# Gated similarity attention followed by grouped top-k mixture-of-experts feed-forward layer

A Trainium2 kernel in raw Bass, and a series of changes to it. Each change is traced through the code, then its result is given.

The kernel normalises four batches of 256 tokens, projects the context to `kv`, forms similarities, normalises them, takes a softmax and adds the gated result to `x`. The feed-forward part runs 18 weight slices (two shared, sixteen routed) over two halves of 512 tokens, which makes 36 steps with two alternating buffers chosen by `par`. The tensor engine multiplies into eight PSUM banks that several stages share, the scalar engine makes high parts, `Exp` and `Silu`, GPSIMD makes the low parts of the weights and the reciprocal roots, and the vector engine does statistics, routing and products. Routing weights go through the DRAM tensor `weight_rows` and return one row at a time, broadcast into `w_row`. Counting semaphores order the engines: an engine waits for a count that stands behind the write of its operand, or behind the last read of its buffer, where another engine made it.

## The inputs

The reference program's inputs, by name, type and shape:

~~~text
x: float32 [4, 256, 256]
ctx_512: float32 [4, 256, 64]
g_xattn: float32 [1]
g_ffn: float32 [1]
L0_xattn_W_k: float32 [64, 64]
L0_xattn_b_k: float32 [64]
L0_xattn_ln_gamma: float32 [256]
L0_xattn_ln_beta: float32 [256]
L0_ffn_gate_weight: float32 [16, 256]
L0_ffn_e_score_correction_bias: float32 [16]
L0_ffn_gate_w: float32 [16, 128, 256]
L0_ffn_up_w: float32 [16, 128, 256]
L0_ffn_down_w: float32 [16, 256, 128]
L0_ffn_sh_gate_w: float32 [256, 256]
L0_ffn_sh_up_w: float32 [256, 256]
L0_ffn_sh_down_w: float32 [256, 256]
~~~

## The kernel

This version passes the check below.

~~~python
from contextlib import ExitStack
import concourse.bass as bass
from concourse import mybir
F32 = mybir.dt.float32
F32R = mybir.dt.float32r
ALU = mybir.AluOpType
ACT = mybir.ActivationFunctionType
AX = mybir.AxisListType
P = 128
B, S, D = 4, 256, 256
CD = 64
E, FE = 16, 128
FS = 256
GROUPS, TOPK_GROUPS, TOPK = 4, 2, 4
ROUTED_SCALE = 2.5
NT = B * S // P
HALF = 4
HTOK = HALF * P
C = D // P
NSH = FS // P
NF = NSH + E
WCOL = 2 * C * P + D
GU = 2 * C * P
SIM_SCALE = float(D) ** -0.5
LN_EPS, SIM_EPS = 1e-5, 1e-6
PEN = float(2.0 ** 127)
OUT_OF_GROUP = -PEN / 2
WEIGHTED_LAST = (NSH, NSH + 1)
SPLIT_ON_VECTOR = (5, 13)
V_GAMMA, V_BETA, V_BIAS, V_GATES = 0, S, 2 * S, 2 * S + E
VROW = 2 * S + E + 2
def build(nc, x, ctxw, vecs, route_w, w_packed, out):
    x_v = x.rearrange("(t p) d -> p t d", p=P)
    out_v = out.rearrange("(t p) d -> p t d", p=P)
    w_v = w_packed.rearrange("n p c -> p n c")
    weight_rows = nc.dram_tensor("weight_rows", (2 * E, HTOK), F32, kind="Internal").ap()
    with ExitStack() as ctx:
        def sb(name, shape, dt=F32):
            return ctx.enter_context(nc.sbuf_tensor(name, shape, dt))
        def sem(name):
            return ctx.enter_context(nc.semaphore(name))
        bank = [ctx.enter_context(nc.psum_tensor(f"bank{i}", [P, 512], F32)) for i in range(8)]
        gate_ps, up_ps = bank[0:2], bank[2:4]
        acc_ps = [bank[4:6], bank[6:8]]
        kv_ps, kvT_ps = bank[4], bank[5]
        lnT_ps = [bank[0], bank[1], bank[6], bank[7]]
        qT_ps = [bank[2], bank[3], bank[6], bank[7]]
        sim_ps = [bank[0], bank[1], bank[6], bank[7]]
        hT_ps = [bank[2], bank[3], bank[6], bank[7]]
        logitT_ps, logit_ps = [bank[4], bank[6]], [bank[5], bank[7]]
        fin_ps = [bank[4:6], bank[0:2]]
        ident = sb("ident", [P, P])
        fold = sb("fold", [2 * E, E])
        before = sb("before", [P, GROUPS, GROUPS])
        zeros = sb("zeros", [P, HTOK], F32R)
        half_neg = sb("half_neg", [P, 2])
        vec = sb("vec", [P, VROW])
        gamma, beta = vec[:, V_GAMMA:V_GAMMA + S], vec[:, V_BETA:V_BETA + S]
        gates = sb("gates", [P, 2])
        cw = sb("cw", [CD + 1, B * S + CD])
        gw = sb("gw", [P, C, E])
        gw_parts = sb("gw_parts", [P, C, 2 * E], F32R)
        kv = sb("kv", [P, NT, CD])
        kvT = sb("kvT", [CD, B * S])
        xs = sb("xs", [P, NT, D])
        ln = sb("ln", [P, NT, D])
        lnT = sb("lnT", [P, B, C, S])
        qT = sb("qT", [CD, B, S])
        centred = sb("centred", [P, NT, S])
        logit = sb("logit", [P, NT, S])
        prob = sb("prob", [P, NT, S])
        x1 = sb("x1", [P, NT, D])
        hid = sb("hid", [P, NT, D])
        hT_hi = sb("hT_hi", [P, 2, C, HTOK], F32R)
        hT_lo = sb("hT_lo", [P, 2, C, HTOK], F32R)
        stats = sb("stats", [P, 3, NT, 6])
        meanvar = sb("meanvar", [P, 3, NT, 2])
        var_eps = sb("var_eps", [P, 3, NT])
        rstd = sb("rstd", [P, 3, NT])
        sim_rstd = sb("sim_rstd", [P, NT])
        neg_max = sb("neg_max", [P, NT])
        exp_sum = sb("exp_sum", [P, NT])
        exp_rec = sb("exp_rec", [P, NT])
        attn_scale = sb("attn_scale", [P, NT])
        logitT = sb("logitT", [2 * E, 2, HTOK])
        inv_score = sb("inv_score", [P, 2, HALF, E])
        score = sb("score", [P, NT, E])
        choice = sb("choice", [P, HALF, E])
        pairs = sb("pairs", [P, HALF * GROUPS, 6])
        gscore = sb("gscore", [P, HALF, GROUPS])
        beats = sb("beats", [P, HALF, GROUPS * GROUPS])
        ties = sb("ties", [P, HALF, GROUPS * GROUPS])
        rank = sb("rank", [P, HALF * GROUPS])
        masked = sb("masked", [P, HALF, E])
        top8 = sb("top8", [P, HALF, 8])
        replaced = sb("replaced", [P, HALF, E])
        picked = sb("picked", [P, HALF, E])
        pick_w = sb("pick_w", [P, HALF, E])
        w_sum = sb("w_sum", [P, HALF])
        w_rec = sb("w_rec", [P, HALF])
        w_tok = sb("w_tok", [P, 2, E, HALF])
        w_blk = sb("w_blk", [P, 2, E * HALF])
        w_raw = sb("w_raw", [P, NF, WCOL])
        w_hi, w_lo = sb("w_hi", [P, 2, WCOL], F32R), sb("w_lo", [P, 2, WCOL], F32R)
        w_row = sb("w_row", [P, 2, HTOK])
        silu_g = sb("silu_g", [P, 2, HTOK])
        weighted = sb("weighted", [P, 2, HTOK])
        act_f = sb("act_f", [P, 2, HTOK])
        act_hi, act_lo = sb("act_hi", [P, 2, HTOK], F32R), sb("act_lo", [P, 2, HTOK], F32R)
        ffnT = sb("ffnT", [P, 2, C, HTOK])
        x_in = [sem(f"x_in{b}") for b in range(B)]
        ctxw_in, vec_in, gw_in = sem("ctxw_in"), sem("vec_in"), sem("gw_in")
        w_in = [sem(f"w_in{i}") for i in range(2)]
        row_in = [sem(f"row_in{i}") for i in range(2)]
        rows_out, out_done = sem("rows_out"), sem("out_done")
        ident_ready, consts_ready = sem("ident_ready"), sem("consts_ready")
        gates_ready, zeros_ready, warm_done = sem("gates_ready"), sem("zeros_ready"), sem("warm_done")
        kv_done, kvT_done = sem("kv_done"), sem("kvT_done")
        kv_ready, kvT_ready = sem("kv_ready"), sem("kvT_ready")
        dve_order = sem("dve_order")
        var_ready, rstd_ready = sem("var_ready"), sem("rstd_ready")
        def per_batch(name):
            return [sem(f"{name}{b}") for b in range(B)]
        ln_ready, lnT_done, lnT_ready = per_batch("ln_ready"), per_batch("lnT_done"), per_batch("lnT_ready")
        qT_done, qT_ready = per_batch("qT_done"), per_batch("qT_ready")
        sim_done, sim_read = per_batch("sim_done"), per_batch("sim_read")
        max_ready, exp_ready = per_batch("max_ready"), per_batch("exp_ready")
        hid_ready, hT_done = per_batch("hid_ready"), per_batch("hT_done")
        hThi_ready, hTlo_ready = per_batch("hThi_ready"), per_batch("hTlo_ready")
        gwhi_ready, gwlo_ready = sem("gwhi_ready"), sem("gwlo_ready")
        logitT_done, logitT_ready = sem("logitT_done"), sem("logitT_ready")
        logit_done, score_ready, blk_ready = sem("logit_done"), sem("score_ready"), sem("blk_ready")
        hi_gu, hi_d = sem("hi_gu"), sem("hi_d")
        lo_gu, lo_d = sem("lo_gu"), sem("lo_d")
        gate_done, up_done, down_done = sem("gate_done"), sem("up_done"), sem("down_done")
        silu_done, weighted_done = sem("silu_done"), sem("weighted_done")
        act_done, acthi_done, actlo_done = sem("act_done"), sem("acthi_done"), sem("actlo_done")
        ffn0_ready, ffn1_ready = sem("ffn0_ready"), sem("ffn1_ready")
        fin_done, res_ready = sem("fin_done"), sem("res_ready")
        block = ctx.enter_context(nc.Block())
        def tiles(b):
            return (2 * b, 2 * b + 1)
        def each_step(eng, step, between):
            def straight(first, last):
                for k in range(first, last):
                    step(k, k % 2, k)
                    for piece in between.get(k, ()):
                        piece()
            def loop(first, last):
                with eng.Fori(first // 2, last // 2) as j:
                    for s in range(2):
                        step(2 * j + s, s, first)
            straight(0, NF + 2)
            loop(NF + 2, 2 * NF - 2)
            straight(2 * NF - 2, 2 * NF)
        @block.sync
        def _(sp):
            def load_slice(n, par):
                sp.dma_start(w_raw[:, bass.ds(n, 1), :], w_v[:, bass.ds(n, 1), :]).then_inc(w_in[par], 16)
            def load_row(row, par):
                sp.dma_start(w_row[:, par, :], weight_rows[bass.ds(row, 1), :].partition_broadcast(P)
                             .rearrange("p o t -> p (o t)")).then_inc(row_in[par], 16)
            def write_rows(h):
                sp.wait_ge(blk_ready, h + 1)
                rows = weight_rows[h * E:(h + 1) * E, :].rearrange("(c n) (t q k) -> c q (n t) k", c=2, q=4, k=32)
                for c in range(2):
                    sp.dma_start(rows[c], w_blk[:, h, 32 * c:32 * c + 32]).then_inc(rows_out, 16)
                sp.wait_ge(rows_out, 32 * (h + 1))
            for b in range(B):
                sp.dma_start(xs[:, 2 * b:2 * b + 2, :], x_v[:, 2 * b:2 * b + 2, :]).then_inc(x_in[b], 16)
            ahead = 8
            for n in range(ahead):
                if n >= 2:
                    sp.wait_ge(w_in[n % 2], 16 * (n // 2))
                load_slice(n, n % 2)
            write_rows(0)
            load_row(0, 0)
            load_row(1, 1)
            with sp.Fori(ahead // 2, NF // 2) as j:
                for s in range(2):
                    sp.wait_ge(w_in[s], 16 * j)
                    load_slice(2 * j + s, s)
                    sp.wait_ge(act_done, 2 * j + (s + 1 - ahead + NSH))
                    load_row(2 * j + (s + 2 - ahead), s)
            with sp.Fori(NF // 2, NF // 2 + (ahead - 4) // 2) as j:
                for s in range(2):
                    sp.wait_ge(act_done, 2 * j + (s + 1 - ahead + NSH))
                    load_row(2 * j + (s + 2 - ahead), s)
            write_rows(1)
            with sp.Fori(E // 2, E) as j:
                for s in range(2):
                    sp.wait_ge(act_done, 2 * j + (s - 1 + 2 * NSH))
                    load_row(2 * j + s, s)
            for b in range(B):
                sp.wait_ge(res_ready, b + 1)
                sp.dma_start(out_v[:, 2 * b:2 * b + 2, :], x1[:, 2 * b:2 * b + 2, :]).then_inc(out_done, 16)
            sp.wait_ge(out_done, 16 * B)
        @block.gpsimd
        def _(pool):
            nc.gpsimd.memset(half_neg[:], -0.5).then_inc(consts_ready, 1)
            nc.gpsimd.memset(ident[:], 0.0).then_inc(ident_ready, 1)
            pool.wait_ge(ident_ready, 1)
            nc.gpsimd.affine_select(out=ident[:], in_=ident[:], compare_op=ALU.not_equal, fill=1.0,
                                    base=0, pattern=[[-1, P]], channel_multiplier=1).then_inc(ident_ready, 1)
            nc.gpsimd.memset(before[:], 0.0).then_inc(consts_ready, 1)
            pool.wait_ge(consts_ready, 2)
            for g in range(GROUPS):
                nc.gpsimd.memset(before[:, g, g:g + 1], 0.5 - TOPK_GROUPS).then_inc(consts_ready, 1)
                if g >= 1:
                    nc.gpsimd.memset(before[:, g, 0:g], 1.0).then_inc(consts_ready, 1)
            roots = [0]
            def root(layer, b):
                roots[0] += 1
                pool.wait_ge(var_ready, roots[0])
                t = slice(2 * b, 2 * b + 2)
                nc.gpsimd.tensor_tensor(rstd[:, layer, t], var_eps[:, layer, t], half_neg[:], ALU.pow)\
                  .then_inc(rstd_ready, 1)
            def low(k, n, par, cols, high, done):
                pool.wait_ge(high, k + 1)
                nc.gpsimd.tensor_tensor(w_lo[:, par, cols], w_raw[:, bass.ds(n, 1), cols].rearrange("p o c -> p (o c)"),
                                        w_hi[:, par, cols].bitcast(F32), ALU.subtract).then_inc(done, 1)
            def low_gu(k, n, par):
                low(k, n, par, slice(0, GU), hi_gu, lo_gu)
            def low_d(k, n, par):
                low(k, n, par, slice(GU, WCOL), hi_d, lo_d)
            def step(k, par, first):
                base = 0 if first + 2 < NF else NF
                if first + 2 < 2 * NF:
                    low_gu(k + 2, k + (2 - base), par)
                base = 0 if first + 1 < NF else NF
                if first + 1 < 2 * NF:
                    low_d(k + 1, k + (1 - base), 1 - par)
            for b in range(B):
                root(0, b)
            pool.wait_ge(gwhi_ready, 1)
            nc.gpsimd.tensor_tensor(gw_parts[:, :, E:2 * E], gw[:], gw_parts[:, :, 0:E].bitcast(F32), ALU.subtract)\
              .then_inc(gwlo_ready, 1)
            root(1, 0)
            root(1, 1)
            low_gu(0, 0, 0)
            low_d(0, 0, 0)
            root(2, 0)
            root(2, 1)
            low_gu(1, 1, 1)
            root(1, 2)
            each_step(pool, step, {1: [lambda: root(1, 3)], 6: [lambda: root(2, 2)], 8: [lambda: root(2, 3)]})
        @block.scalar
        def _(act):
            act.dma_start(cw[:], ctxw).then_inc(ctxw_in, 16)
            act.dma_start(vec[:], vecs.partition_broadcast(P).rearrange("p o v -> p (o v)")).then_inc(vec_in, 16)
            act.dma_start(gw[:], route_w.rearrange("(c p) e -> p c e", p=P)).then_inc(gw_in, 16)
            def high(n, par, cols, done):
                nc.scalar.copy(w_hi[:, par, cols], w_raw[:, bass.ds(n, 1), cols].rearrange("p o c -> p (o c)"))\
                  .then_inc(done, 1)
            def high_gu(k, n, par, landed, free=True):
                if landed is not None:
                    act.wait_ge(w_in[par], landed)
                if free:
                    act.wait_ge(up_done, k - 1)
                high(n, par, slice(0, GU), hi_gu)
            def high_d(k, n, par, free=True):
                if free:
                    act.wait_ge(down_done, k - 1)
                high(n, par, slice(GU, WCOL), hi_d)
            def kvT_copy(h):
                act.wait_ge(kvT_done, h + 1)
                nc.scalar.copy(kvT[:, h * HTOK:(h + 1) * HTOK], kvT_ps[0:CD, :]).then_inc(kvT_ready, 1)
            def kv_copy(h):
                act.wait_ge(kv_done, h + 1)
                nc.scalar.copy(kv[:, HALF * h:HALF * h + HALF, :].rearrange("p t d -> p (t d)"),
                               kv_ps[:, 0:HALF * CD]).then_inc(kv_ready, 1)
            def ln_copy(b):
                act.wait_ge(lnT_done[b], 1)
                nc.scalar.copy(lnT[:, b, :, :].rearrange("p c t -> p (c t)"), lnT_ps[b][:, :])\
                  .then_inc(lnT_ready[b], 1)
            def q_copy(b):
                act.wait_ge(qT_done[b], 1)
                nc.scalar.copy(qT[:, b, :], qT_ps[b][0:CD, 0:S]).then_inc(qT_ready[b], 1)
            def softmax_exp(b):
                act.wait_ge(max_ready[b], 1)
                for t in tiles(b):
                    nc.scalar.activation(prob[:, t, :], logit[:, t, :], ACT.Exp, bias=neg_max[:, t:t + 1],
                                         accum_out=exp_sum[:, t:t + 1]).then_inc(exp_ready[b], 1)
            def hidden_high(b):
                act.wait_ge(hT_done[b], 1)
                nc.scalar.copy(hT_hi[:, b // 2, :, b % 2 * S:(b % 2 + 1) * S],
                               hT_ps[b][:, :].rearrange("p (c t) -> p c t", c=C)).then_inc(hThi_ready[b], 1)
            def logitT_copy(h):
                act.wait_ge(logitT_done, h + 1)
                nc.scalar.copy(logitT[:, h, :], logitT_ps[h][0:2 * E, :]).then_inc(logitT_ready, 1)
            def logit_exp(h):
                act.wait_ge(logit_done, h + 1)
                nc.scalar.activation(inv_score[:, h, :, :], logit_ps[h][:, 0:HALF * E].rearrange("p (t e) -> p t e", e=E),
                                     ACT.Exp, scale=-1.0).then_inc(score_ready, 1)
            def step(k, par, first):
                split_here = k not in SPLIT_ON_VECTOR if first < NF else True
                act.wait_ge(gate_done, k + 1)
                if first >= 2:
                    act.wait_ge(act_done, k - 1)
                nc.scalar.activation(silu_g[:, par, :], gate_ps[par][:, :], ACT.Silu).then_inc(silu_done, 1)
                base = 0 if first + 2 < NF else NF
                if first + 2 < 2 * NF:
                    high_gu(k + 2, k + (2 - base), par, None if base else 8 * (k + (2 - par)) + 16)
                if split_here:
                    act.wait_ge(act_done, k + 1)
                    if first >= 2:
                        act.wait_ge(down_done, k - 1)
                    nc.scalar.copy(act_hi[:, par, :], act_f[:, par, :]).then_inc(acthi_done, 1)
                else:
                    table_change[k]()
                base = 0 if first + 1 < NF else NF
                if first + 1 < 2 * NF:
                    high_d(k + 1, k + (1 - base), 1 - par, first >= 1)
            def ffn_copy(h):
                act.wait_ge(down_done, NF * (h + 1))
                nc.scalar.copy(ffnT[:, h, 0, :], acc_ps[h][0][:, :]).then_inc(ffn0_ready, 1)
            table_change = {5: lambda: (softmax_exp(2), softmax_exp(3)), 13: lambda: logit_exp(1)}
            act.wait_ge(vec_in, 16)
            nc.scalar.activation(gates[:], vec[:, V_GATES:V_GATES + 2], ACT.Tanh).then_inc(gates_ready, 1)
            act.wait_ge(gw_in, 16)
            nc.scalar.copy(gw_parts[:, :, 0:E], gw[:]).then_inc(gwhi_ready, 1)
            kv_copy(0)
            kvT_copy(0)
            ln_copy(0)
            ln_copy(1)
            q_copy(0)
            q_copy(1)
            kv_copy(1)
            kvT_copy(1)
            high_gu(0, 0, 0, 16, False)
            ln_copy(2)
            ln_copy(3)
            q_copy(2)
            q_copy(3)
            softmax_exp(0)
            high_d(0, 0, 0, False)
            high_gu(1, 1, 1, 16, False)
            softmax_exp(1)
            hidden_high(0)
            hidden_high(1)
            logitT_copy(0)
            logit_exp(0)
            each_step(act, step, {
                10: [lambda: hidden_high(2)],
                11: [lambda: hidden_high(3)],
                12: [lambda: logitT_copy(1)],
                NF: [lambda: ffn_copy(0)],
            })
            ffn_copy(1)
        @block.vector
        def _(dve):
            order = [0]
            def link(ins):
                order[0] += 1
                ins.then_inc(dve_order, 1)
                dve.wait_ge(dve_order, order[0])
            def mean_var(layer, b, source, scale2, eps):
                for t in tiles(b):
                    ins = nc.vector.bn_stats(stats[:, layer, t, :], source(t))
                link(ins)
                for t in tiles(b):
                    ins = nc.vector.bn_aggr(meanvar[:, layer, t, :], stats[:, layer, t, :])
                link(ins)
                ts = slice(2 * b, 2 * b + 2)
                nc.vector.tensor_scalar(var_eps[:, layer, ts], meanvar[:, layer, ts, 1], scale2, eps,
                                        ALU.mult, ALU.add).then_inc(var_ready, 1)
            def normalise(layer, b, n_root, source, dst, ready):
                dve.wait_ge(rstd_ready, n_root)
                for t in tiles(b):
                    nc.vector.tensor_scalar(dst[:, t, :], source[:, t, :], meanvar[:, layer, t, 0:1],
                                            rstd[:, layer, t:t + 1], ALU.subtract, ALU.mult).then_inc(ready[b], 1)
            def x_stats(b):
                dve.wait_ge(x_in[b], 16)
                mean_var(0, b, lambda t: xs[:, t, :], 1.0, LN_EPS)
            def sim_of(b, t):
                return sim_ps[b][:, (t % 2) * S:(t % 2 + 1) * S]
            def sim_stats(b):
                dve.wait_ge(sim_done[b], 1)
                mean_var(1, b, lambda t: sim_of(b, t), SIM_SCALE ** 2, SIM_EPS)
            def sim_centre(b):
                for t in tiles(b):
                    nc.vector.scalar_tensor_tensor(centred[:, t, :], sim_of(b, t), meanvar[:, 1, t, 0:1], gamma,
                                                   ALU.subtract, ALU.mult).then_inc(sim_read[b], 1)
            def sim_logits(b, n_root):
                ts = slice(2 * b, 2 * b + 2)
                dve.wait_ge(rstd_ready, n_root)
                link(nc.vector.tensor_scalar(sim_rstd[:, ts], rstd[:, 1, ts], SIM_SCALE, None, ALU.mult))
                dve.wait_ge(sim_read[b], 2)
                for t in tiles(b):
                    ins = nc.vector.scalar_tensor_tensor(logit[:, t, :], centred[:, t, :], sim_rstd[:, t:t + 1],
                                                         beta, ALU.mult, ALU.add)
                link(ins)
                nc.vector.tensor_reduce(neg_max[:, ts], logit[:, ts, :], AX.X, ALU.max, negate=True)\
                  .then_inc(max_ready[b], 1)
            def residual(b):
                ts = slice(2 * b, 2 * b + 2)
                dve.wait_ge(exp_ready[b], 2)
                link(nc.vector.reciprocal(exp_rec[:, ts], exp_sum[:, ts]))
                link(nc.vector.tensor_scalar(attn_scale[:, ts], exp_rec[:, ts], gates[:, 0:1], None, ALU.mult))
                for t in tiles(b):
                    ins = nc.vector.scalar_tensor_tensor(x1[:, t, :], prob[:, t, :], attn_scale[:, t:t + 1],
                                                         xs[:, t, :], ALU.mult, ALU.add)
                link(ins)
            def x1_stats(b):
                mean_var(2, b, lambda t: x1[:, t, :], 1.0, LN_EPS)
            def hidden_low(b):
                dve.wait_ge(hThi_ready[b], 1)
                cols = slice(b % 2 * S, (b % 2 + 1) * S)
                nc.vector.tensor_tensor(hT_lo[:, b // 2, :, cols], hT_ps[b][:, :].rearrange("p (c t) -> p c t", c=C),
                                        hT_hi[:, b // 2, :, cols].bitcast(F32), ALU.subtract)\
                  .then_inc(hTlo_ready[b], 1)
            def step(k, par, first):
                dve.wait_ge(silu_done, k + 1)
                gated = silu_g
                late = first in WEIGHTED_LAST
                if not late and not (first < NSH or NF <= first < NF + NSH):
                    routed = k + (1 - NSH if first < NF else 1 - 2 * NSH)
                    dve.wait_ge(row_in[par], 8 * (routed + (1 - par)))
                    nc.vector.tensor_tensor(weighted[:, par, :], silu_g[:, par, :], w_row[:, par, :], ALU.mult)\
                      .then_inc(weighted_done, 1)
                    dve.wait_ge(weighted_done, routed - len(WEIGHTED_LAST))
                    gated = weighted
                dve.wait_ge(up_done, k + 1)
                if first >= 2:
                    dve.wait_ge(actlo_done, k - 1)
                ins = nc.vector.tensor_tensor(act_f[:, par, :], up_ps[par][:, :], gated[:, par, :], ALU.mult)
                if late:
                    link(ins)
                    dve.wait_ge(row_in[par], 16)
                    ins = nc.vector.tensor_tensor(act_f[:, par, :], act_f[:, par, :], w_row[:, par, :], ALU.mult)
                ins.then_inc(act_done, 1)
                if first >= 2:
                    dve.wait_ge(down_done, k - 1)
                if first < NF and k in SPLIT_ON_VECTOR:
                    dve.wait_ge(act_done, k + 1)
                    nc.vector.tensor_copy(act_hi[:, par, :], act_f[:, par, :]).then_inc(acthi_done, 1)
                dve.wait_ge(acthi_done, k + 1)
                nc.vector.tensor_tensor(act_lo[:, par, :], act_f[:, par, :], act_hi[:, par, :].bitcast(F32),
                                        ALU.subtract).then_inc(actlo_done, 1)
            member = choice[:].rearrange("p t (g m) -> p (t g) m", g=GROUPS)
            def rank_groups(h):
                def grid(a):
                    return a.rearrange("p t (g h) -> p t g h", g=GROUPS)
                dve.wait_ge(score_ready, h + 1)
                bias = vec[:, V_BIAS:V_BIAS + E].unsqueeze(1).to_broadcast([P, HALF, E])
                link(nc.vector.tensor_scalar(inv_score[:, h], inv_score[:, h], 1.0, None, ALU.add))
                link(nc.vector.reciprocal(score[:, HALF * h:HALF * h + HALF, :], inv_score[:, h]))
                link(nc.vector.tensor_tensor(choice[:], score[:, HALF * h:HALF * h + HALF, :], bias, ALU.add))
                nc.vector.tensor_tensor(pairs[:, :, 0:3], member[:, :, 0:3], member[:, :, 1:4], ALU.add)
                nc.vector.tensor_tensor(pairs[:, :, 3:5], member[:, :, 0:2], member[:, :, 2:4], ALU.add)
                link(nc.vector.tensor_tensor(pairs[:, :, 5:6], member[:, :, 0:1], member[:, :, 3:4], ALU.add))
                link(nc.vector.tensor_reduce(gscore[:].rearrange("p t g -> p (t g)"), pairs[:], AX.X, ALU.max))
                other = gscore[:].unsqueeze(2).to_broadcast([P, HALF, GROUPS, GROUPS])
                own = gscore[:].unsqueeze(3).to_broadcast([P, HALF, GROUPS, GROUPS])
                nc.vector.tensor_tensor(grid(beats[:]), other, own, ALU.is_gt)
                link(nc.vector.tensor_tensor(grid(ties[:]), other, own, ALU.is_equal))
                earlier = before[:].rearrange("p g h -> p (g h)").unsqueeze(1).to_broadcast([P, HALF, GROUPS * GROUPS])
                link(nc.vector.tensor_tensor(ties[:], ties[:], earlier, ALU.mult))
                link(nc.vector.tensor_tensor(beats[:], beats[:], ties[:], ALU.add))
                link(nc.vector.tensor_reduce(rank[:], beats[:].rearrange("p t (g h) -> p (t g) h", g=GROUPS),
                                             AX.X, ALU.add))
            def mask_groups():
                link(nc.vector.scalar_tensor_tensor(masked[:].rearrange("p t (g m) -> p (t g) m", g=GROUPS),
                                                    rank[:].unsqueeze(2).to_broadcast([P, HALF * GROUPS, E // GROUPS]),
                                                    -PEN, member, ALU.mult, ALU.min))
                for t in range(HALF):
                    ins = nc.vector.max(top8[:, t, :], masked[:, t, :])
                link(ins)
                link(nc.vector.memset(top8[:, :, TOPK:8], OUT_OF_GROUP))
                for t in range(HALF):
                    ins = nc.vector.match_replace(replaced[:, t, :], top8[:, t, :], masked[:, t, :], OUT_OF_GROUP)
                link(ins)
            def pick_experts(h):
                link(nc.vector.tensor_tensor(picked[:], masked[:], replaced[:], ALU.not_equal))
                link(nc.vector.tensor_tensor(pick_w[:], picked[:], score[:, HALF * h:HALF * h + HALF, :], ALU.mult))
                link(nc.vector.tensor_reduce(w_sum[:], pick_w[:], AX.X, ALU.add))
                link(nc.vector.tensor_scalar(w_sum[:], w_sum[:], 1.0 / ROUTED_SCALE, 1e-20 / ROUTED_SCALE,
                                             ALU.mult, ALU.add))
                link(nc.vector.reciprocal(w_rec[:], w_sum[:]))
                link(nc.vector.tensor_tensor(w_tok[:, h, :, :].rearrange("p e t -> p t e"), pick_w[:],
                                             w_rec[:].unsqueeze(2).to_broadcast([P, HALF, E]), ALU.mult))
                nc.vector.transpose(w_blk[:, h, :], w_tok[:, h, :, :].rearrange("p e t -> p (e t)"))\
                  .then_inc(blk_ready, 1)
            def ffn_copy(h):
                dve.wait_ge(down_done, NF * (h + 1))
                nc.vector.tensor_copy(ffnT[:, h, 1, :], acc_ps[h][1][:, :]).then_inc(ffn1_ready, 1)
            def result(h):
                for b in range(2):
                    t = HALF * h + 2 * b
                    dve.wait_ge(fin_done, 2 * h + b + 1)
                    nc.vector.scalar_tensor_tensor(x1[:, t:t + 2, :].rearrange("p t d -> p (t d)"),
                                                   fin_ps[h][b][:, :], gates[:, 1:2],
                                                   x1[:, t:t + 2, :].rearrange("p t d -> p (t d)"),
                                                   ALU.mult, ALU.add).then_inc(res_ready, 1)
            nc.vector.memset(zeros[:].bitcast(F32), 0.0).then_inc(zeros_ready, 1)
            x_stats(0)
            x_stats(1)
            normalise(0, 0, 1, xs, ln, ln_ready)
            normalise(0, 1, 2, xs, ln, ln_ready)
            dve.wait_ge(ident_ready, 2)
            nc.vector.tensor_tensor(fold[:], ident[0:2 * E, 0:E], ident[0:2 * E, E:2 * E], ALU.add)\
              .then_inc(ident_ready, 1)
            x_stats(2)
            x_stats(3)
            normalise(0, 2, 3, xs, ln, ln_ready)
            normalise(0, 3, 4, xs, ln, ln_ready)
            dve.wait_ge(vec_in, 16)
            sim_stats(0)
            sim_centre(0)
            sim_stats(1)
            sim_logits(0, 5)
            sim_centre(1)
            sim_logits(1, 6)
            dve.wait_ge(gates_ready, 1)
            residual(0)
            x1_stats(0)
            residual(1)
            x1_stats(1)
            normalise(2, 0, 7, x1, hid, hid_ready)
            normalise(2, 1, 8, x1, hid, hid_ready)
            hidden_low(0)
            hidden_low(1)
            sim_stats(2)
            sim_centre(2)
            dve.wait_ge(consts_ready, 2 + 2 * GROUPS - 1)
            rank_groups(0)
            each_step(dve, step, {
                0: [lambda: mask_groups(), lambda: pick_experts(0)],
                1: [lambda: sim_stats(3), lambda: sim_centre(3)],
                2: [lambda: sim_logits(2, 9)],
                3: [lambda: sim_logits(3, 10)],
                5: [lambda: residual(2)],
                6: [lambda: x1_stats(2)],
                7: [lambda: residual(3)],
                8: [lambda: x1_stats(3)],
                9: [lambda: normalise(2, 2, 11, x1, hid, hid_ready)],
                10: [lambda: normalise(2, 3, 12, x1, hid, hid_ready), lambda: hidden_low(2)],
                11: [lambda: hidden_low(3)],
                14: [lambda: rank_groups(1)],
                15: [mask_groups],
                16: [lambda: pick_experts(1)],
                NF: [lambda: ffn_copy(0)],
                NF + 1: [lambda: result(0)],
            })
            ffn_copy(1)
            result(1)
        @block.tensor
        def _(pe):
            wk = cw[:, B * S:B * S + CD]
            def project(h):
                for t in range(HALF):
                    last = nc.tensor.matmul(kv_ps[:, t * CD:(t + 1) * CD], cw[:, (HALF * h + t) * P:(HALF * h + t + 1) * P],
                                            wk, start=True, stop=True)
                last.then_inc(kv_done, 1)
                nc.tensor.matmul(kvT_ps[0:CD, :], wk, cw[:, h * HTOK:(h + 1) * HTOK], start=True, stop=True)\
                  .then_inc(kvT_done, 1)
            def transposes(b, dst, source, ready, done):
                for i, t in enumerate(tiles(b)):
                    pe.wait_ge(ready[b], i + 1)
                    for c in range(C):
                        last = nc.tensor.transpose(dst[b][:, c * S + i * P:c * S + (i + 1) * P],
                                                   source[:, t, c * P:(c + 1) * P], ident[:])
                last.then_inc(done[b], 1)
            def query(b):
                pe.wait_ge(lnT_ready[b], 1)
                pe.wait_ge(kv_ready, b // 2 + 1)
                for c in range(C):
                    last = nc.tensor.matmul(qT_ps[b][0:CD, 0:S], kv[:, 2 * b + c, :], lnT[:, b, c, :],
                                            start=(c == 0), stop=(c == C - 1))
                last.then_inc(qT_done[b], 1)
            def similarity(b):
                pe.wait_ge(qT_ready[b], 1)
                pe.wait_ge(kvT_ready, b // 2 + 1)
                for i in range(2):
                    last = nc.tensor.matmul(sim_ps[b][:, i * S:(i + 1) * S], qT[:, b, i * P:(i + 1) * P],
                                            kvT[:, b * S:(b + 1) * S], start=True, stop=True)
                last.then_inc(sim_done[b], 1)
            def hidden(b):
                pe.wait_ge(sim_read[b], 2)
                transposes(b, hT_ps, hid, hid_ready, hT_done)
            def route(h):
                for b in (2 * h, 2 * h + 1):
                    pe.wait_ge(hThi_ready[b], 1)
                pe.wait_ge(gwlo_ready, 1)
                pe.wait_ge(kv_ready, 2)
                pe.wait_ge(kvT_ready, 2)
                moving = [(c, m) for m in (hT_hi, hT_lo) for c in range(C)]
                for i, (c, m) in enumerate(moving):
                    if i == C:
                        for b in (2 * h, 2 * h + 1):
                            pe.wait_ge(hTlo_ready[b], 1)
                    last = nc.tensor.matmul(logitT_ps[h][0:2 * E, :], gw_parts[:, c, :], m[:, h, c, :],
                                            start=(i == 0), stop=(i == len(moving) - 1))
                last.then_inc(logitT_done, 1)
            def route_back(h):
                pe.wait_ge(logitT_ready, h + 1)
                pe.wait_ge(ident_ready, 3)
                for t in range(HALF):
                    last = nc.tensor.matmul(logit_ps[h][:, t * E:(t + 1) * E], logitT[:, h, t * P:(t + 1) * P],
                                            fold[:], start=True, stop=True)
                last.then_inc(logit_done, 1)
            def product(dst, w0, moving, par):
                for i, (m_hi, m_lo) in enumerate(moving):
                    cols = slice(w0 + i * P, w0 + (i + 1) * P)
                    for r, (w, m) in enumerate(((w_hi, m_hi), (w_hi, m_lo), (w_lo, m_hi))):
                        last = nc.tensor.matmul(dst, w[:, par, cols], m, start=i == r == 0,
                                                stop=i == len(moving) - 1 and r == 2, skip_group_check=True)
                return last
            def gate_up(k, par, half, first):
                pe.wait_ge(hi_gu, k + 1)
                pe.wait_ge(lo_gu, k + 1)
                moving = [(hT_hi[:, half, c, :], hT_lo[:, half, c, :]) for c in range(C)]
                if first >= 2:
                    pe.wait_ge(silu_done, k - 1)
                product(gate_ps[par][:, :], 0, moving, par).then_inc(gate_done, 1)
                if first == 0:
                    route_back(0)
                if first >= 2:
                    pe.wait_ge(act_done, k - 1)
                product(up_ps[par][:, :], C * P, moving, par).then_inc(up_done, 1)
            def down(k, par, half, start):
                pe.wait_ge(hi_d, k + 1)
                pe.wait_ge(acthi_done, k + 1)
                parts = ((w_hi, act_hi, None), (w_lo, act_hi, lo_d), (w_hi, act_lo, actlo_done))
                for i, (w, m, ready) in enumerate(parts):
                    if ready is not None:
                        pe.wait_ge(ready, k + 1)
                    for c in range(C):
                        cols = slice(GU + c * P, GU + (c + 1) * P)
                        last = nc.tensor.matmul(acc_ps[half][c][:, :], w[:, par, cols], m[:, par, :],
                                                start=start and i == 0, stop=i == 2, skip_group_check=True)
                last.then_inc(down_done, 1)
            def step(k, par, first):
                gate_up(k, par, int(first >= NF), first)
                if first == 1:
                    pe.wait_ge(score_ready, 1)
                if first == NF + 1:
                    pe.wait_ge(score_ready, 2)
                if first >= 1:
                    down(k - 1, 1 - par, int(first - 1 >= NF), first - 1 in (0, NF))
            def finish(h):
                pe.wait_ge(ffn0_ready, h + 1)
                pe.wait_ge(ffn1_ready, h + 1)
                for b in range(2):
                    if h == 1:
                        pe.wait_ge(silu_done, 2 * NF - 1 + b)
                    for i in range(2):
                        for c in range(C):
                            tok = slice((2 * b + i) * P, (2 * b + i + 1) * P)
                            last = nc.tensor.transpose(fin_ps[h][b][:, i * D + c * P:i * D + (c + 1) * P],
                                                       ffnT[:, h, c, tok], ident[:])
                    last.then_inc(fin_done, 1)
            def keep_warm(n):
                for i in range(n):
                    last = nc.tensor.matmul(bank[5][:, :], zeros[:, 0:P], zeros[:], start=True, stop=True)
                last.then_inc(warm_done, 1)
            pe.wait_ge(ctxw_in, 16)
            project(0)
            pe.wait_ge(ident_ready, 2)
            transposes(0, lnT_ps, ln, ln_ready, lnT_done)
            transposes(1, lnT_ps, ln, ln_ready, lnT_done)
            query(0)
            query(1)
            similarity(0)
            similarity(1)
            pe.wait_ge(kvT_ready, 1)
            project(1)
            transposes(2, lnT_ps, ln, ln_ready, lnT_done)
            transposes(3, lnT_ps, ln, ln_ready, lnT_done)
            for b in (2, 3):
                query(b)
            for b in (2, 3):
                similarity(b)
            pe.wait_ge(zeros_ready, 1)
            keep_warm(26)
            hidden(0)
            hidden(1)
            route(0)
            each_step(pe, step, {
                10: [lambda: hidden(2)],
                11: [lambda: hidden(3)],
                12: [lambda: route(1)],
                13: [lambda: route_back(1)],
                NF + 1: [lambda: finish(0)],
            })
            down(2 * NF - 1, 1, 1, False)
            finish(1)
def kernel(x, ctx_512, g_xattn, g_ffn, L0_xattn_W_k, L0_xattn_b_k, L0_xattn_ln_gamma, L0_xattn_ln_beta,
           L0_ffn_gate_weight, L0_ffn_e_score_correction_bias, L0_ffn_gate_w, L0_ffn_up_w, L0_ffn_down_w,
           L0_ffn_sh_gate_w, L0_ffn_sh_up_w, L0_ffn_sh_down_w):
    import numpy as np
    import concourse.bacc as bacc
    from concourse.bass_utils import run_bass_kernel_spmd as run
    def arr(a):
        return np.asarray(a)
    def slices(gate, up, down):
        n = gate.shape[0]
        parts = [w.transpose(0, 2, 1).reshape(n, C, P, P).transpose(0, 2, 1, 3).reshape(n, P, C * P)
                 for w in (gate, up)]
        return np.concatenate(parts + [down.transpose(0, 2, 1)], axis=2)
    tokens = B * S
    ctxT = arr(ctx_512).reshape(tokens, CD).T
    ones = np.ones((1, tokens), np.float32)
    wk = np.concatenate([arr(L0_xattn_W_k).T, arr(L0_xattn_b_k).reshape(1, CD)], axis=0)
    sh = slices(arr(L0_ffn_sh_gate_w).reshape(NSH, P, D), arr(L0_ffn_sh_up_w).reshape(NSH, P, D),
                arr(L0_ffn_sh_down_w).reshape(D, NSH, P).transpose(1, 0, 2))
    arrays = {
        "x_in": arr(x).reshape(tokens, D),
        "ctxw_in": np.concatenate([np.concatenate([ctxT, ones], axis=0), wk], axis=1),
        "vecs_in": np.concatenate([arr(a).reshape(-1) for a in (
            L0_xattn_ln_gamma, L0_xattn_ln_beta, L0_ffn_e_score_correction_bias, g_xattn, g_ffn)]).reshape(1, -1),
        "route_in": arr(L0_ffn_gate_weight).T,
        "w_in": np.concatenate([sh, slices(arr(L0_ffn_gate_w), arr(L0_ffn_up_w), arr(L0_ffn_down_w))], axis=0),
    }
    arrays = {k: np.ascontiguousarray(v) for k, v in arrays.items()}
    nc = bacc.Bacc("TRN2", target_bir_lowering=False, num_devices=1)
    args = [nc.dram_tensor(k, v.shape, F32, kind="ExternalInput").ap() for k, v in arrays.items()]
    out = nc.dram_tensor("out", (tokens, D), F32, kind="ExternalOutput").ap()
    build(nc, *args, out)
    r = run(nc, [arrays], core_ids=[0])
    return r.results[0]["out"].reshape(B, S, D)
~~~

## The check

Each version is built for the chip and then run in the instruction-level simulator with its race detector on. The run must end, and the outputs must be finite and agree with the reference within bounds. A version can fail by a data race (a PSUM bank conflict among them), a semaphore race, a deadlock, NaN or inf, wrong values, a read of memory that it has not written, or a refusal by the build. The simulator fills memory that was never written with NaN and refuses most reads of bytes that still belong to an earlier tile.

## Change 1, to the kernel above

~~~diff
--- before.py
+++ after.py
@@ -580,15 +580,12 @@
                 transposes(b, hT_ps, hid, hid_ready, hT_done)
             def route(h):
                 for b in (2 * h, 2 * h + 1):
-                    pe.wait_ge(hThi_ready[b], 1)
+                    pe.wait_ge(hTlo_ready[b], 1)
                 pe.wait_ge(gwlo_ready, 1)
                 pe.wait_ge(kv_ready, 2)
                 pe.wait_ge(kvT_ready, 2)
-                moving = [(c, m) for m in (hT_hi, hT_lo) for c in range(C)]
+                moving = [(c, m) for c in range(C) for m in (hT_hi, hT_lo)]
                 for i, (c, m) in enumerate(moving):
-                    if i == C:
-                        for b in (2 * h, 2 * h + 1):
-                            pe.wait_ge(hTlo_ready[b], 1)
                     last = nc.tensor.matmul(logitT_ps[h][0:2 * E, :], gw_parts[:, c, :], m[:, h, c, :],
                                             start=(i == 0), stop=(i == len(moving) - 1))
                 last.then_inc(logitT_done, 1)
~~~

The change makes `route` wait on `hTlo_ready` alone, before its first matmul, and interleaves the `hT_hi` and `hT_lo` products chunk by chunk. Two things are to be checked: whether `hTlo_ready` for both batches also proves that the scalar engine's write of `hT_hi` has landed, and whether the reordered matmuls still form one accumulation group in `logitT_ps[h]` with one start and every product counted once.

On the vector engine `hidden_low(b)` begins with `dve.wait_ge(hThi_ready[b], 1)`, and that count is raised once, by the scalar copy in `hidden_high(b)` that writes `hT_hi`. The subtraction then reads `hT_hi`, writes `hT_lo` and raises `hTlo_ready[b]` on completion. A count of 1 there stands behind both writes, and `route(h)` takes it for batches 2h and 2h + 1. The kernel above waits for the same counts two matmuls later. Those two matmuls raise no semaphore, so the earlier wait closes no circle.

`C` is 2, so `moving` is (0, `hT_hi`), (0, `hT_lo`), (1, `hT_hi`), (1, `hT_lo`): the same four products in another order. `start=(i == 0)` marks only the first, and `stop=(i == len(moving) - 1)` only i = 3. All four write `logitT_ps[h][0:2 * E, :]`, partitions 0–31 of one bank, with no other matmul between them. By the Trainium skill, page "PSUM — Partial Sum Buffer", the first clears the written-bits and overwrites, and the three without that flag add. `logitT_done` rises after a sum that holds every product once.

Verdict: it passes the check.

Result: the version passed the check.

## Change 2, on top of change 1

~~~diff
--- before.py
+++ after.py
@@ -25,7 +25,6 @@
 LN_EPS, SIM_EPS = 1e-5, 1e-6
 PEN = float(2.0 ** 127)
 OUT_OF_GROUP = -PEN / 2
-WEIGHTED_LAST = (NSH, NSH + 1)
 SPLIT_ON_VECTOR = (5, 13)
 V_GAMMA, V_BETA, V_BIAS, V_GATES = 0, S, 2 * S, 2 * S + E
 VROW = 2 * S + E + 2
@@ -184,12 +183,12 @@
                     load_row(2 * j + (s + 2 - ahead), s)
             with sp.Fori(NF // 2, NF // 2 + (ahead - 4) // 2) as j:
                 for s in range(2):
-                    sp.wait_ge(act_done, 2 * j + (s + 1 - ahead + NSH))
+                    sp.wait_ge(weighted_done, 2 * j + (s + 1 - ahead))
                     load_row(2 * j + (s + 2 - ahead), s)
             write_rows(1)
             with sp.Fori(E // 2, E) as j:
                 for s in range(2):
-                    sp.wait_ge(act_done, 2 * j + (s - 1 + 2 * NSH))
+                    sp.wait_ge(weighted_done, 2 * j + (s - 1))
                     load_row(2 * j + s, s)
             for b in range(B):
                 sp.wait_ge(res_ready, b + 1)
@@ -243,7 +242,7 @@
             root(2, 1)
             low_gu(1, 1, 1)
             root(1, 2)
-            each_step(pool, step, {1: [lambda: root(1, 3)], 6: [lambda: root(2, 2)], 8: [lambda: root(2, 3)]})
+            each_step(pool, step, {0: [lambda: root(1, 3)], 6: [lambda: root(2, 2)], 8: [lambda: root(2, 3)]})
         @block.scalar
         def _(act):
             act.dma_start(cw[:], ctxw).then_inc(ctxw_in, 16)
@@ -332,9 +331,9 @@
             ln_copy(3)
             q_copy(2)
             q_copy(3)
-            softmax_exp(0)
             high_d(0, 0, 0, False)
             high_gu(1, 1, 1, 16, False)
+            softmax_exp(0)
             softmax_exp(1)
             hidden_high(0)
             hidden_high(1)
@@ -412,23 +411,18 @@
             def step(k, par, first):
                 dve.wait_ge(silu_done, k + 1)
                 gated = silu_g
-                late = first in WEIGHTED_LAST
-                if not late and not (first < NSH or NF <= first < NF + NSH):
+                if not (first < NSH or NF <= first < NF + NSH):
                     routed = k + (1 - NSH if first < NF else 1 - 2 * NSH)
                     dve.wait_ge(row_in[par], 8 * (routed + (1 - par)))
                     nc.vector.tensor_tensor(weighted[:, par, :], silu_g[:, par, :], w_row[:, par, :], ALU.mult)\
                       .then_inc(weighted_done, 1)
-                    dve.wait_ge(weighted_done, routed - len(WEIGHTED_LAST))
+                    dve.wait_ge(weighted_done, routed)
                     gated = weighted
                 dve.wait_ge(up_done, k + 1)
                 if first >= 2:
                     dve.wait_ge(actlo_done, k - 1)
-                ins = nc.vector.tensor_tensor(act_f[:, par, :], up_ps[par][:, :], gated[:, par, :], ALU.mult)
-                if late:
-                    link(ins)
-                    dve.wait_ge(row_in[par], 16)
-                    ins = nc.vector.tensor_tensor(act_f[:, par, :], act_f[:, par, :], w_row[:, par, :], ALU.mult)
-                ins.then_inc(act_done, 1)
+                nc.vector.tensor_tensor(act_f[:, par, :], up_ps[par][:, :], gated[:, par, :], ALU.mult)\
+                  .then_inc(act_done, 1)
                 if first >= 2:
                     dve.wait_ge(down_done, k - 1)
                 if first < NF and k in SPLIT_ON_VECTOR:
@@ -524,9 +518,11 @@
             sim_centre(2)
             dve.wait_ge(consts_ready, 2 + 2 * GROUPS - 1)
             rank_groups(0)
+            mask_groups()
+            pick_experts(0)
             each_step(dve, step, {
-                0: [lambda: mask_groups(), lambda: pick_experts(0)],
-                1: [lambda: sim_stats(3), lambda: sim_centre(3)],
+                0: [lambda: sim_stats(3)],
+                1: [lambda: sim_centre(3)],
                 2: [lambda: sim_logits(2, 9)],
                 3: [lambda: sim_logits(3, 10)],
                 5: [lambda: residual(2)],
@@ -610,8 +606,6 @@
                 if first >= 2:
                     pe.wait_ge(silu_done, k - 1)
                 product(gate_ps[par][:, :], 0, moving, par).then_inc(gate_done, 1)
-                if first == 0:
-                    route_back(0)
                 if first >= 2:
                     pe.wait_ge(act_done, k - 1)
                 product(up_ps[par][:, :], C * P, moving, par).then_inc(up_done, 1)
@@ -649,8 +643,10 @@
                     last.then_inc(fin_done, 1)
             def keep_warm(n):
                 for i in range(n):
-                    last = nc.tensor.matmul(bank[5][:, :], zeros[:, 0:P], zeros[:], start=True, stop=True)
+                    last = nc.tensor.matmul(bank[3][:, :], zeros[:, 0:P], zeros[:], start=True, stop=True)
                 last.then_inc(warm_done, 1)
+            pe.wait_ge(zeros_ready, 1)
+            keep_warm(8)
             pe.wait_ge(ctxw_in, 16)
             project(0)
             pe.wait_ge(ident_ready, 2)
@@ -668,12 +664,11 @@
                 query(b)
             for b in (2, 3):
                 similarity(b)
-            pe.wait_ge(zeros_ready, 1)
-            keep_warm(26)
             hidden(0)
             hidden(1)
             route(0)
             each_step(pe, step, {
+                0: [lambda: route_back(0)],
                 10: [lambda: hidden(2)],
                 11: [lambda: hidden(3)],
                 12: [lambda: route(1)],
~~~

The change drops `WEIGHTED_LAST`, gates later row loads on `weighted_done`, moves warm-up matmuls to `bank[3]`, and reorders `route_back(0)`, `mask_groups`, `pick_experts(0)`, `softmax_exp(0)` and `root(1, 3)`. Two things are to be checked: whether each `weighted_done` count proves that the `w_row` half being reloaded has been read, and whether the new orders leave no cycle among `logit_done`, `score_ready` and the first steps.

Row r is read by weighted product number r + 1, since `routed` is k − 1 for row k − 2 and k − 3 for row k − 4; that product itself raises `weighted_done`. The middle loop loads row 2j + s − 6 over row 2j + s − 8 and waits for 2j + s − 7. The last loads row 2j + s over row 2j + s − 2 and waits for 2j + s − 1. Both counts are exactly the old row's product. The first loop keeps `act_done`, whose product follows `dve.wait_ge(weighted_done, routed)`.

Tensor step 0 needs `hi_gu` and `lo_gu` at 1, raised before any logit wait. `route_back(0)` then needs `logitT_copy(0)`, which precedes `logit_exp(0)`, and raises `logit_done`. `logit_exp(0)` raises `score_ready` to 1, which frees `rank_groups(0)`, `pick_experts(0)` and the wait in tensor step 1. `pick_experts(0)` raises `blk_ready`, after which the sync engine loads rows 0 and 1, for which vector steps 2 and 3 wait.

`softmax_exp(0)` needs `root(1, 0)`, which precedes `low_gu(0, 0, 0)`. `root(1, 3)` needs the tenth `var_ready`, raised by `sim_stats(3)` after vector step 0. `keep_warm(8)` fills `bank[3]` before its first other user, `query(1)` on the same engine. No circle remains.

Verdict: it passes the check.

Result: the version passed the check.

## Change 3, on top of change 2

~~~diff
--- before.py
+++ after.py
@@ -161,10 +161,11 @@
                              .rearrange("p o t -> p (o t)")).then_inc(row_in[par], 16)
             def write_rows(h):
                 sp.wait_ge(blk_ready, h + 1)
-                rows = weight_rows[h * E:(h + 1) * E, :].rearrange("(c n) (t q k) -> c q (n t) k", c=2, q=4, k=32)
-                for c in range(2):
-                    sp.dma_start(rows[c], w_blk[:, h, 32 * c:32 * c + 32]).then_inc(rows_out, 16)
-                sp.wait_ge(rows_out, 32 * (h + 1))
+                rows = weight_rows[h * E:(h + 1) * E, :].rearrange("(c n) (t q k) -> q (n t) c k", c=2, q=4, k=32)
+                for q in range(4):
+                    sp.dma_start(rows[q], w_blk[32 * q:32 * q + 32, h, :].rearrange("p (c k) -> p c k", c=2))\
+                      .then_inc(rows_out, 16)
+                sp.wait_ge(rows_out, 64 * (h + 1))
             for b in range(B):
                 sp.dma_start(xs[:, 2 * b:2 * b + 2, :], x_v[:, 2 * b:2 * b + 2, :]).then_inc(x_in[b], 16)
             ahead = 8
@@ -179,7 +180,7 @@
                 for s in range(2):
                     sp.wait_ge(w_in[s], 16 * j)
                     load_slice(2 * j + s, s)
-                    sp.wait_ge(act_done, 2 * j + (s + 1 - ahead + NSH))
+                    sp.wait_ge(weighted_done, 2 * j + (s + 1 - ahead))
                     load_row(2 * j + (s + 2 - ahead), s)
             with sp.Fori(NF // 2, NF // 2 + (ahead - 4) // 2) as j:
                 for s in range(2):
~~~

The change has `write_rows` store `w_blk` with four DMAs over 32 partitions each, and the first row loop wait on `weighted_done`. Two things are to be checked: whether the four transfers fill `weight_rows` in the old layout and `rows_out` reaches 64 per half only when all have landed, and whether each `weighted_done` value proves that `w_row[:, s, :]` has been read before `load_row` overwrites it.

In both layouts n has 8 values and t has 4, and `w_blk` partition 32q + 4n + t, column 32c + k goes to row 8c + n, column 128t + 32q + k of the half. The new `rows[q]` is [32, 2, 32] over (4n + t, c, k), and its source slice is 32 partitions by c by k, with the partition in dim 0. Strides 512 for n and 128 for t merge into one step of 128, so the order agrees. Each transfer adds at most 16 to `rows_out`. The Trainium skill, page "DMA: Bandwidth & Descriptors", says only the full 16 means landed, so 64, and then 128, requires every share of every transfer. `load_row` follows that wait on the same queue.

The first loop runs j = 4 to 8, loads rows 2 to 11 and waits for `weighted_done` 1 to 10. Row 2j + s − 6 replaces row 2j + s − 8, read by product 2j + s − 7, the one whose completion makes the count. That product uses a row already requested two loads earlier, and step 2j + s − 6 needs no slice from this iteration, so each wait is reachable and safe.

Verdict: it passes the check.

Result: the version passed the check.

## Change 4, on top of change 2

~~~diff
--- before.py
+++ after.py
@@ -161,10 +161,11 @@
                              .rearrange("p o t -> p (o t)")).then_inc(row_in[par], 16)
             def write_rows(h):
                 sp.wait_ge(blk_ready, h + 1)
-                rows = weight_rows[h * E:(h + 1) * E, :].rearrange("(c n) (t q k) -> c q (n t) k", c=2, q=4, k=32)
-                for c in range(2):
-                    sp.dma_start(rows[c], w_blk[:, h, 32 * c:32 * c + 32]).then_inc(rows_out, 16)
-                sp.wait_ge(rows_out, 32 * (h + 1))
+                rows = weight_rows[h * E:(h + 1) * E, :].rearrange("(c n) (t q k) -> q (n t) c k", c=2, q=4, k=32)
+                for q in range(4):
+                    sp.dma_start(rows[q], w_blk[32 * q:32 * q + 32, h, :].rearrange("p (c k) -> p c k", c=2))\
+                      .then_inc(rows_out, 16)
+                sp.wait_ge(rows_out, 64 * (h + 1))
             for b in range(B):
                 sp.dma_start(xs[:, 2 * b:2 * b + 2, :], x_v[:, 2 * b:2 * b + 2, :]).then_inc(x_in[b], 16)
             ahead = 8
@@ -179,16 +180,16 @@
                 for s in range(2):
                     sp.wait_ge(w_in[s], 16 * j)
                     load_slice(2 * j + s, s)
-                    sp.wait_ge(act_done, 2 * j + (s + 1 - ahead + NSH))
+                    sp.wait_ge(weighted_done, 2 * j + (s + 1 - ahead))
                     load_row(2 * j + (s + 2 - ahead), s)
             with sp.Fori(NF // 2, NF // 2 + (ahead - 4) // 2) as j:
                 for s in range(2):
-                    sp.wait_ge(weighted_done, 2 * j + (s + 1 - ahead))
+                    sp.wait_ge(act_done, 2 * j + (s + 1 - ahead + NSH))
                     load_row(2 * j + (s + 2 - ahead), s)
             write_rows(1)
             with sp.Fori(E // 2, E) as j:
                 for s in range(2):
-                    sp.wait_ge(weighted_done, 2 * j + (s - 1))
+                    sp.wait_ge(act_done, 2 * j + (s - 1 + 2 * NSH))
                     load_row(2 * j + s, s)
             for b in range(B):
                 sp.wait_ge(res_ready, b + 1)
~~~

The change stores `w_blk` with four DMAs, moves the first row loop to `weighted_done`, and returns the two later row loops to `act_done`. Two things are to be checked: whether the `act_done` thresholds in the later loops are reachable and follow the last read of the `w_row` half being reloaded, and whether each `rows[q]` names the same elements, in the same order, as its `w_blk` slice.

Row r is read in step r + 2 for r below 16 and in step r + 4 from 16 on; step k raises `act_done` to k + 1 after `dve.wait_ge(weighted_done, routed)`, so that count covers its read of `w_row`. The middle loop loads rows 12 to 15 behind counts 13 to 16: row 12 waits for step 12, which read row 10. The last loop loads rows 16 to 31 behind 19 to 34. Row 16 waits for step 18, past step 16 that read row 14; row 18 waits for step 20, which read row 16; row 31 waits for step 33, which read row 29. Steps 18 and 19 use no row, and row r there waits for step r + 2 while step r + 4 needs it, so every count is reached. The first loop's counts 1 to 10 are the products that read rows 0 to 9.

`rows[q]` runs over (4n + t, c, k) and names expert 8c + n, token 128t + 32q + k. The source runs over the same 32, 2 and 32, from partition 32q + 4n + t and column 32c + k, where the block transpose placed that expert and token. Four increments of 16 give the 64 per half.

Verdict: it passes the check.

Result: the version passed the check.

## Change 5, on top of change 2

~~~diff
--- before.py
+++ after.py
@@ -161,10 +161,11 @@
                              .rearrange("p o t -> p (o t)")).then_inc(row_in[par], 16)
             def write_rows(h):
                 sp.wait_ge(blk_ready, h + 1)
-                rows = weight_rows[h * E:(h + 1) * E, :].rearrange("(c n) (t q k) -> c q (n t) k", c=2, q=4, k=32)
-                for c in range(2):
-                    sp.dma_start(rows[c], w_blk[:, h, 32 * c:32 * c + 32]).then_inc(rows_out, 16)
-                sp.wait_ge(rows_out, 32 * (h + 1))
+                rows = weight_rows[h * E:(h + 1) * E, :].rearrange("(c n) (t q k) -> q (n t) c k", c=2, q=4, k=32)
+                for q in range(4):
+                    sp.dma_start(rows[q], w_blk[32 * q:32 * q + 32, h, :].rearrange("p (c k) -> p c k", c=2))\
+                      .then_inc(rows_out, 16)
+                sp.wait_ge(rows_out, 64 * (h + 1))
             for b in range(B):
                 sp.dma_start(xs[:, 2 * b:2 * b + 2, :], x_v[:, 2 * b:2 * b + 2, :]).then_inc(x_in[b], 16)
             ahead = 8
@@ -179,7 +180,7 @@
                 for s in range(2):
                     sp.wait_ge(w_in[s], 16 * j)
                     load_slice(2 * j + s, s)
-                    sp.wait_ge(act_done, 2 * j + (s + 1 - ahead + NSH))
+                    sp.wait_ge(weighted_done, 2 * j + (s + 1 - ahead))
                     load_row(2 * j + (s + 2 - ahead), s)
             with sp.Fori(NF // 2, NF // 2 + (ahead - 4) // 2) as j:
                 for s in range(2):
@@ -242,7 +243,7 @@
             root(2, 1)
             low_gu(1, 1, 1)
             root(1, 2)
-            each_step(pool, step, {0: [lambda: root(1, 3)], 6: [lambda: root(2, 2)], 8: [lambda: root(2, 3)]})
+            each_step(pool, step, {1: [lambda: root(1, 3)], 6: [lambda: root(2, 2)], 8: [lambda: root(2, 3)]})
         @block.scalar
         def _(act):
             act.dma_start(cw[:], ctxw).then_inc(ctxw_in, 16)
@@ -331,9 +332,9 @@
             ln_copy(3)
             q_copy(2)
             q_copy(3)
+            softmax_exp(0)
             high_d(0, 0, 0, False)
             high_gu(1, 1, 1, 16, False)
-            softmax_exp(0)
             softmax_exp(1)
             hidden_high(0)
             hidden_high(1)
@@ -664,11 +665,12 @@
                 query(b)
             for b in (2, 3):
                 similarity(b)
+            pe.wait_ge(zeros_ready, 1)
+            keep_warm(26)
             hidden(0)
             hidden(1)
             route(0)
             each_step(pe, step, {
-                0: [lambda: route_back(0)],
                 10: [lambda: hidden(2)],
                 11: [lambda: hidden(3)],
                 12: [lambda: route(1)],
~~~

The change stores `w_blk` with four DMAs, gates the first row loop on `weighted_done`, moves `root(1, 3)` and `softmax_exp(0)`, adds `keep_warm(26)` before `hidden(0)`, and removes `route_back(0)` from the tensor engine's step pieces. Two things are to be checked: whether nothing in `bank[3]` is still needed when `keep_warm(26)` writes it, and whether every wait on `logit_done` has an increment that can reach it.

`qT_ps[1]` is `bank[3]`: `query(1)` writes it, and `q_copy(1)` reads it and raises `qT_ready[1]`. `similarity(1)` waits on that count ahead of `keep_warm(26)`. The next user is `hidden(1)`, later on the same engine, which overwrites the bank. Nothing in it is still needed, and `zeros_ready` is raised by the first vector instruction.

`logit_done` is raised only in `route_back(h)`. The version it starts from calls `route_back(0)` only in the entry for step 0, which the diff deletes, so `13: [lambda: route_back(1)],` is the one call left. On the scalar engine `logit_exp(0)` stands before all steps and waits for `logit_done` 1 with the count at 0. It is the source of the first `score_ready`.

The tensor engine passes step 0 and the `gate_up` of step 1, then stops at `pe.wait_ge(score_ready, 1)` and never gets to step 13. The vector engine stops on the same count in `rank_groups(0)`. GPSIMD stops in step 0 wanting `hi_gu` 3; the scalar engine has raised 2, and its third lies behind `logit_exp(0)`. The circle is closed.

Verdict: it deadlocks.

Result: the version deadlocked.

~~~text
DeadlockException: Deadlock detected!
simulate(): machine quiescent with 32 timeline(s) still parked — deadlock:
  core 0 I-1465: parked on SemWait { wait: SyncWait { sync_type: semaphore, id: 182, ant_name: Some("score_ready"), wait_mode: sem_ge_imm, wait_value: Some(1), wait_reg: None }, receive_overhead_ns: 12 }
  core 0 I-2165: parked on DeviceAcquire { device: Engine { engine: Activation, component: WAIT_STAGE }, role: OTHER, parts: DeviceParts { mask: 65535, mode: 0 } }
  core 0 I-244: parked on SemWait { wait: SyncWait { sync_type: semaphore, id: 184, ant_name: Some("hi_gu"), wait_mode: sem_ge_imm, wait_value: Some(3), wait_reg: None }, receive_overhead_ns: 35 }
  core 0 I-246: parked on DeviceAcquire { device: Engine { engine: Pool, component: WAIT_STAGE }, role: OTHER, parts: DeviceParts { mask: 65535, mode: 0 } }
[cut]
~~~

## Change 6, on top of change 2

~~~diff
--- before.py
+++ after.py
@@ -161,10 +161,11 @@
                              .rearrange("p o t -> p (o t)")).then_inc(row_in[par], 16)
             def write_rows(h):
                 sp.wait_ge(blk_ready, h + 1)
-                rows = weight_rows[h * E:(h + 1) * E, :].rearrange("(c n) (t q k) -> c q (n t) k", c=2, q=4, k=32)
-                for c in range(2):
-                    sp.dma_start(rows[c], w_blk[:, h, 32 * c:32 * c + 32]).then_inc(rows_out, 16)
-                sp.wait_ge(rows_out, 32 * (h + 1))
+                rows = weight_rows[h * E:(h + 1) * E, :].rearrange("(c n) (t q k) -> q (n t) c k", c=2, q=4, k=32)
+                for q in range(4):
+                    sp.dma_start(rows[q], w_blk[32 * q:32 * q + 32, h, :].rearrange("p (c k) -> p c k", c=2))\
+                      .then_inc(rows_out, 16)
+                sp.wait_ge(rows_out, 64 * (h + 1))
             for b in range(B):
                 sp.dma_start(xs[:, 2 * b:2 * b + 2, :], x_v[:, 2 * b:2 * b + 2, :]).then_inc(x_in[b], 16)
             ahead = 8
@@ -179,7 +180,7 @@
                 for s in range(2):
                     sp.wait_ge(w_in[s], 16 * j)
                     load_slice(2 * j + s, s)
-                    sp.wait_ge(act_done, 2 * j + (s + 1 - ahead + NSH))
+                    sp.wait_ge(weighted_done, 2 * j + (s + 1 - ahead))
                     load_row(2 * j + (s + 2 - ahead), s)
             with sp.Fori(NF // 2, NF // 2 + (ahead - 4) // 2) as j:
                 for s in range(2):
@@ -242,7 +243,7 @@
             root(2, 1)
             low_gu(1, 1, 1)
             root(1, 2)
-            each_step(pool, step, {0: [lambda: root(1, 3)], 6: [lambda: root(2, 2)], 8: [lambda: root(2, 3)]})
+            each_step(pool, step, {1: [lambda: root(1, 3)], 6: [lambda: root(2, 2)], 8: [lambda: root(2, 3)]})
         @block.scalar
         def _(act):
             act.dma_start(cw[:], ctxw).then_inc(ctxw_in, 16)
@@ -331,9 +332,9 @@
             ln_copy(3)
             q_copy(2)
             q_copy(3)
+            softmax_exp(0)
             high_d(0, 0, 0, False)
             high_gu(1, 1, 1, 16, False)
-            softmax_exp(0)
             softmax_exp(1)
             hidden_high(0)
             hidden_high(1)
~~~

The change stores `w_blk` with four DMAs, gates the first row loop on `weighted_done`, and moves `softmax_exp(0)` ahead of `high_d(0, 0, 0, False)` and `root(1, 3)` after step 1. Two things are to be checked: whether `max_ready[0]` can be reached without `hi_d` or the second `hi_gu` increment, and whether the four `rows[q]` transfers leave `weight_rows` in the layout that `load_row` reads.

`max_ready[0]` is raised by `sim_logits(0, 5)`, which needs `rstd_ready` 5, that is `root(1, 0)`. On GPSIMD that call follows four `root(0, b)` calls and the `gw_parts` subtraction, and stands ahead of `low_gu(0, 0, 0)` and `low_d(0, 0, 0)`, so no `hi_gu` or `hi_d` count precedes it. The similarities of batches 0 and 1 need only copies that the scalar engine issues before `softmax_exp(0)`. `low_d(0, 0, 0)` waits longer for `hi_d` 1, but behind it stands `root(2, 0)`, which serves `hid`, not `max_ready[0]`.

`root(1, 3)` after step 1 still gives the tenth `rstd_ready`; its user `sim_logits(3, 10)` comes after vector step 3, and GPSIMD step 1 needs only scalar step 1.

`rows[q]` at (4n + t, c, k) is row 8c + n, column 128t + 32q + k of the half. Its source, partition 32q + 4n + t and column 32c + k, holds that expert and token after the 32×32 block transpose. The four transfers cover 8,192 elements, `rows_out` reaches 64 per half, and `load_row` reads after it. The first row loop waits for product 2j + s − 7, the reader of the row replaced.

Verdict: it passes the check.

Result: the version passed the check.
